# Whole PixArt residual block (four-layer bidirectional minGRU and ternary FFN), raw Bass with a time-ordered planner and per-engine queues

A Trainium2 kernel in raw Bass, reviewed for correctness before it was run.

## The reference

~~~python
import numpy as np
import jax
import jax.numpy as jnp
def _softmax(x, axis=-1):
    return jax.nn.softmax(x, axis=axis)
def _gelu(x):
    return jax.nn.gelu(x, approximate=True)
def _silu(x):
    return jax.nn.silu(x)
def _sigmoid(x):
    return jax.nn.sigmoid(x)
def _layernorm(x, axis=-1, eps=1e-05):
    m = jnp.mean(x, axis=axis, keepdims=True)
    v = jnp.var(x, axis=axis, keepdims=True)
    return (x - m) / jnp.sqrt(v + eps)
def _scatter_add(tgt, idx, src, axis=0):
    return tgt.at[idx].add(src)
def _segment_sum(src, seg, n):
    return jax.ops.segment_sum(src, seg, n)
kernel_name = 'mk_pixart_resid_d1_seqx_r2_48d257'
def setup_inputs(seed: int=0):
    np.random.seed(seed)
    _w = jnp.asarray
    def _rec_inputs():
        import jax
        import jax.numpy as jnp
        _rk = jax.random.key(seed)
        x = 7.22e-05 + 1 * jax.random.normal(jax.random.fold_in(_rk, 1), (8, 512, 512), jnp.float32)
        _lenS = 512 - jax.random.randint(jax.random.fold_in(_rk, 7), (8,), 0, max(1, 512 // 4) + 1, jnp.int32)
        _lenS2 = 512 - jax.random.randint(jax.random.fold_in(_rk, 8), (8,), 0, max(1, 512 // 4) + 1, jnp.int32)
        _ctx_1024P = jax.random.normal(jax.random.fold_in(_rk, 11), (8, 16, 512), jnp.float32)
        _ctx_1024c = jax.random.dirichlet(jax.random.fold_in(_rk, 511), 0.3 * jnp.ones((16,), jnp.float32), (8, 512))
        _ctx_1024t = jnp.einsum('bsk,bkd->bsd', _ctx_1024c, _ctx_1024P)
        _ctx_1024t = _ctx_1024t * jax.lax.rsqrt(jnp.mean(jnp.square(_ctx_1024t)) + 1e-12) * 0.953939
        ctx_1024 = 5.54337e-07 + 0.0180436 * (_ctx_1024t + 0.3 * jax.random.normal(jax.random.fold_in(_rk, 611), (8, 512, 512), jnp.float32))
        cond_1024 = 0.000192168 + 0.0182672 * jax.random.normal(jax.random.fold_in(_rk, 12), (8, 512), jnp.float32)
        return (x, ctx_1024, cond_1024)
    x, ctx_1024, cond_1024 = _rec_inputs()
    def _L0_xcond_setup():
        import jax, jax.numpy as jnp
        import numpy as np
        B, S, H, L = (4, 1024, 512, 4)
        CLAMP_LO, CLAMP_HI = (1e-08, 1.0 - 1e-08)
        LN_EPS = 1e-05
        def _linear_scan(a, b):
            def combine(left, right):
                al, bl = left
                ar, br = right
                return (ar * al, ar * bl + br)
            _, h = jax.lax.associative_scan(combine, (a, b), axis=1)
            return h
        def _mingru(x, Wz, bz, Wh, bh):
            z = jax.nn.sigmoid(jnp.einsum('bsi,hi->bsh', x, Wz) + bz)
            h_tilde = jnp.tanh(jnp.einsum('bsi,hi->bsh', x, Wh) + bh)
            a = jnp.clip(1.0 - z, CLAMP_LO, CLAMP_HI)
            return _linear_scan(a, z * h_tilde)
        def _layernorm(x, gamma, beta):
            mu = jnp.mean(x, axis=-1, keepdims=True)
            var = jnp.mean(jnp.square(x - mu), axis=-1, keepdims=True)
            return (x - mu) * jax.lax.rsqrt(var + LN_EPS) * gamma + beta
        def _stack(x, Wz, bz, Wh, bh, gamma, beta):
            h = x
            for i in range(L):
                h_new = _mingru(h, Wz[i], bz[i], Wh[i], bh[i])
                if i > 0:
                    h_new = h_new + h
                h = _layernorm(h_new, gamma, beta)
            return h
        key = jax.random.key(seed)
        ks = jax.random.split(key, 13)
        s = 1.0 / np.sqrt(H)
        u = lambda k, shape: jax.random.uniform(k, shape, jnp.float32, -s, s)
        return {'x': jax.random.normal(ks[0], (B, S, H), jnp.float32), 'fwd_Wz': u(ks[1], (L, H, H)), 'fwd_bz': u(ks[2], (L, H)), 'fwd_Wh': u(ks[3], (L, H, H)), 'fwd_bh': u(ks[4], (L, H)), 'bwd_Wz': u(ks[5], (L, H, H)), 'bwd_bz': u(ks[6], (L, H)), 'bwd_Wh': u(ks[7], (L, H, H)), 'bwd_bh': u(ks[8], (L, H)), 'fusion_W': u(ks[9], (H, 2 * H)), 'fusion_b': u(ks[10], (H,)), 'ln_gamma': jnp.ones((H,), jnp.float32), 'ln_beta': jnp.zeros((H,), jnp.float32)}
    _L0_xcond_all = _L0_xcond_setup()
    _L0_xcond_in = {k: v for k, v in _L0_xcond_all.items() if k in ('fusion_W', 'fusion_b', 'ln_gamma', 'ln_beta')}
    del _L0_xcond_all
    def _L0_ffn_setup():
        import jax, jax.numpy as jnp
        import numpy as np
        EPS = 1e-06
        LN_EPS = 1e-05
        def _absmean_core(W):
            gamma = jnp.mean(jnp.abs(W)) + EPS
            Ws = W / gamma
            Wq = jnp.sign(Ws) * jnp.minimum(jnp.round(jnp.abs(Ws)), 1.0)
            return (Wq, gamma)
        @jax.custom_vjp
        def absmean(W):
            return _absmean_core(W)[0]
        def _absmean_fwd(W):
            Wq, gamma = _absmean_core(W)
            return (Wq, gamma)
        def _absmean_bwd(gamma, g):
            return (g / gamma,)
        absmean.defvjp(_absmean_fwd, _absmean_bwd)
        def layernorm(x, w, b, eps=LN_EPS):
            mu = jnp.mean(x, axis=-1, keepdims=True)
            var = jnp.mean((x - mu) ** 2, axis=-1, keepdims=True)
            return (x - mu) * jax.lax.rsqrt(var + eps) * w + b
        key = jax.random.key(seed)
        k1, k2, k3 = jax.random.split(key, 3)
        d, h = (512, 2048)
        B, T = (8, 1024)
        return {'x': jax.random.normal(k1, (B, T, d), jnp.float32), 'W_fc': jax.random.normal(k2, (h, d), jnp.float32), 'ln_w': jnp.ones((h,), jnp.float32), 'ln_b': jnp.zeros((h,), jnp.float32), 'W_proj': jax.random.normal(k3, (d, h), jnp.float32)}
    _L0_ffn_all = _L0_ffn_setup()
    _L0_ffn_in = {k: v for k, v in _L0_ffn_all.items() if k in ('W_fc', 'ln_w', 'ln_b', 'W_proj')}
    del _L0_ffn_all
    return {'x': x, 'ctx_1024': ctx_1024, 'cond_1024': cond_1024, 'L0_xcond_fusion_W': _L0_xcond_in['fusion_W'], 'L0_xcond_fusion_b': _L0_xcond_in['fusion_b'], 'L0_xcond_ln_gamma': _L0_xcond_in['ln_gamma'], 'L0_xcond_ln_beta': _L0_xcond_in['ln_beta'], 'L0_ffn_W_fc': _L0_ffn_in['W_fc'], 'L0_ffn_ln_w': _L0_ffn_in['ln_w'], 'L0_ffn_ln_b': _L0_ffn_in['ln_b'], 'L0_ffn_W_proj': _L0_ffn_in['W_proj']}
def reference(x, ctx_1024, cond_1024, L0_xcond_fusion_W, L0_xcond_fusion_b, L0_xcond_ln_gamma, L0_xcond_ln_beta, L0_ffn_W_fc, L0_ffn_ln_w, L0_ffn_ln_b, L0_ffn_W_proj):
    import jax
    import jax.numpy as jnp
    def _L0_xcond_ref(x, fwd_Wz, fwd_bz, fwd_Wh, fwd_bh, bwd_Wz, bwd_bz, bwd_Wh, bwd_bh, fusion_W, fusion_b, ln_gamma, ln_beta):
        import jax, jax.numpy as jnp
        import numpy as np
        B, S, H, L = (4, 1024, 512, 4)
        CLAMP_LO, CLAMP_HI = (1e-08, 1.0 - 1e-08)
        LN_EPS = 1e-05
        def _linear_scan(a, b):
            def combine(left, right):
                al, bl = left
                ar, br = right
                return (ar * al, ar * bl + br)
            _, h = jax.lax.associative_scan(combine, (a, b), axis=1)
            return h
        def _mingru(x, Wz, bz, Wh, bh):
            z = jax.nn.sigmoid(jnp.einsum('bsi,hi->bsh', x, Wz) + bz)
            h_tilde = jnp.tanh(jnp.einsum('bsi,hi->bsh', x, Wh) + bh)
            a = jnp.clip(1.0 - z, CLAMP_LO, CLAMP_HI)
            return _linear_scan(a, z * h_tilde)
        def _layernorm(x, gamma, beta):
            mu = jnp.mean(x, axis=-1, keepdims=True)
            var = jnp.mean(jnp.square(x - mu), axis=-1, keepdims=True)
            return (x - mu) * jax.lax.rsqrt(var + LN_EPS) * gamma + beta
        def _stack(x, Wz, bz, Wh, bh, gamma, beta):
            h = x
            for i in range(L):
                h_new = _mingru(h, Wz[i], bz[i], Wh[i], bh[i])
                if i > 0:
                    h_new = h_new + h
                h = _layernorm(h_new, gamma, beta)
            return h
        h_fwd = _stack(x, fwd_Wz, fwd_bz, fwd_Wh, fwd_bh, ln_gamma, ln_beta)
        h_bwd = _stack(jnp.flip(x, axis=1), bwd_Wz, bwd_bz, bwd_Wh, bwd_bh, ln_gamma, ln_beta)
        h_bwd = jnp.flip(h_bwd, axis=1)
        h_comb = jnp.concatenate([h_fwd, h_bwd], axis=-1)
        return jnp.einsum('bsi,hi->bsh', h_comb, fusion_W) + fusion_b
    def _L0_ffn_ref(x, W_fc, ln_w, ln_b, W_proj):
        import jax, jax.numpy as jnp
        import numpy as np
        EPS = 1e-06
        LN_EPS = 1e-05
        def _absmean_core(W):
            gamma = jnp.mean(jnp.abs(W)) + EPS
            Ws = W / gamma
            Wq = jnp.sign(Ws) * jnp.minimum(jnp.round(jnp.abs(Ws)), 1.0)
            return (Wq, gamma)
        @jax.custom_vjp
        def absmean(W):
            return _absmean_core(W)[0]
        def _absmean_fwd(W):
            Wq, gamma = _absmean_core(W)
            return (Wq, gamma)
        def _absmean_bwd(gamma, g):
            return (g / gamma,)
        absmean.defvjp(_absmean_fwd, _absmean_bwd)
        def layernorm(x, w, b, eps=LN_EPS):
            mu = jnp.mean(x, axis=-1, keepdims=True)
            var = jnp.mean((x - mu) ** 2, axis=-1, keepdims=True)
            return (x - mu) * jax.lax.rsqrt(var + eps) * w + b
        h = jnp.einsum('btd,hd->bth', x, absmean(W_fc))
        h = jax.nn.gelu(h, approximate=False)
        h = layernorm(h, ln_w, ln_b)
        return jnp.einsum('bth,dh->btd', h, absmean(W_proj))
    x = x + _L0_xcond_ref(_layernorm(x, axis=-1), ctx_1024, cond_1024, ctx_1024, cond_1024, ctx_1024, cond_1024, ctx_1024, cond_1024, L0_xcond_fusion_W, L0_xcond_fusion_b, L0_xcond_ln_gamma, L0_xcond_ln_beta)
    x = x + _L0_ffn_ref(_layernorm(x, axis=-1), L0_ffn_W_fc, L0_ffn_ln_w, L0_ffn_ln_b, L0_ffn_W_proj)
    return x
_drawn_inputs = setup_inputs
def setup_inputs(seed=0):
    import zlib
    import numpy as np
    out = dict(_drawn_inputs(seed))
    spreads = {'L0_xcond_ln_gamma': (1.0, 0.2),
     'L0_xcond_ln_beta': (0.0, 0.1),
     'L0_ffn_ln_w': (1.0, 0.2),
     'L0_ffn_ln_b': (0.0, 0.1)}
    factors = {}
    for name, (base, spread) in spreads.items():
        noise = np.random.default_rng([zlib.crc32(name.encode()), seed]).standard_normal(out[name].shape)
        drawn = base * np.exp(spread * noise) if base else spread * noise
        out[name] = jnp.asarray(drawn.astype(out[name].dtype))
    for name, factor in factors.items():
        out[name] = (out[name] * factor).astype(out[name].dtype)
    return out
~~~

## The kernel

A first version; none has passed the check yet.

The kernel computes the full block in one launch. Phase one normalises x and runs the four bidirectional minGRU layers as 56 jobs pitched T apart, and phase two runs fusion, GELU, layer norm and the ternary projections in 32 units pitched U apart. A Python heap of planned times fixes each engine's instruction order. Every op lists the ops it depends on, and the queue turns these into semaphore waits. Phase two's buffers reuse phase one's SBUF, and hi/lo float32r splits keep the matmuls close to fp32.

~~~python
import heapq
from contextlib import ExitStack
import concourse.bass as bass
from concourse import mybir
F32 = mybir.dt.float32
F32R = mybir.dt.float32r
ALU = mybir.AluOpType
ACT = mybir.ActivationFunctionType
AX_X = mybir.AxisListType.X
RADD = bass.bass_isa.ReduceOp.add
NB = 8
S = 512
HID = 2048
L = 4
KC = 4
EPS = 1e-5
T = 12.4
U = 20.0
class Op:
    def __init__(self, fn, waits, sem):
        self.fn, self.waits, self.sem = fn, waits, sem
        self.at = None
        self.used = False
class Queues:
    def __init__(self, engines):
        self.order = {e: [] for e in engines}
    def add(self, eng, fn, waits, sem=None):
        flat, todo = [], list(waits)
        while todo:
            w = todo.pop()
            if isinstance(w, (list, tuple)):
                todo += w
            elif w is not None:
                flat.append(w)
        for o in flat:
            o.used = True
        op = Op(fn, flat, sem)
        self.order[eng].append(op)
        return op
    def count(self):
        total = {}
        for eng, ops in self.order.items():
            for o in ops:
                if o.used or o.sem:
                    name = o.sem or eng
                    total[name] = total.get(name, 0) + (16 if o.sem else 1)
                    o.at = (name, total[name])
        return total
    def emit(self, eng, e, sems):
        seen = {}
        for o in self.order[eng]:
            need = {}
            for w in o.waits:
                name, value = w.at
                need[name] = max(need.get(name, 0), value)
            for name, value in need.items():
                if seen.get(name, 0) < value:
                    e.wait_ge(sems[name], value)
                    seen[name] = value
            last = o.fn(e)
            if o.at:
                last.then_inc(sems[o.at[0]], 16 if o.sem else 1)
class Ring:
    def __init__(self, n, first=None):
        self.n, self.i = n, 0
        self.free = [first] * n
    def take(self):
        i = self.i % self.n
        self.i += 1
        w = self.free[i]
        assert w != "held", "a buffer is taken before its release is planned"
        self.free[i] = "held"
        return i, w
    def give(self, i, *ops):
        self.free[i] = list(ops)
def pixart_block(nc, x, wt, cond, fwt, fb, gamma, beta, fct, lnw, lnb, pjt, out):
    hs = nc.dram_tensor("hs_scratch", [NB * 4, 128, 2, KC, 128], F32, kind="Internal").ap()
    q = Queues(["pe", "act", "dve", "pool", "sp"])
    ctx, p1, p2 = ExitStack(), ExitStack(), ExitStack()
    def sb(stack, name, shape, dt=F32):
        return stack.enter_context(nc.sbuf_tensor(name, shape, dt))
    def pe(fn, *w):
        return q.add("pe", fn, w)
    def act(fn, *w):
        return q.add("act", fn, w)
    def dve(fn, *w):
        return q.add("dve", fn, w)
    def pool(fn, *w):
        return q.add("pool", fn, w)
    def dma(sem, fn, *w):
        return q.add("sp", fn, w, sem=sem)
    heap = []
    def at(t, fn):
        heapq.heappush(heap, (t, len(heap) + at.n, fn))
        at.n += 1000
    at.n = 0
    ident = sb(ctx, "ident", [128, 128])
    nhalf = sb(ctx, "nhalf", [128, 4])
    tiny = sb(ctx, "tiny", [128, 1])
    condt = sb(ctx, "condt", [128, L, KC])
    gam = sb(ctx, "gam", [128, KC])
    bet = sb(ctx, "bet", [128, KC])
    asum = sb(ctx, "asum", [128, 32])
    ssum = sb(ctx, "ssum", [128, 2])
    tot = sb(ctx, "tot", [128, 2])
    th = sb(ctx, "th", [128, 2])
    nth = sb(ctx, "nth", [128, 2])
    NST = 4
    bn = sb(ctx, "bn", [128, NST, 4, 6])
    mv = sb(ctx, "mv", [128, NST, 4, 2])
    ve = sb(ctx, "ve", [128, NST, 4])
    rs = sb(ctx, "rs", [128, NST, 4])
    nb = sb(ctx, "nb", [128, NST, 4])
    stg = sb(ctx, "stg", [128, 512])
    xbuf = sb(ctx, "xbuf", [128, 4, 512])
    WH, WL, AH, AL = [], [], [], []
    for l in range(L):
        WH.append(sb(p1, f"WH{l}", [128, KC, 512], F32R))
        WL.append(sb(p1, f"WL{l}", [128, KC, 512], F32R))
    for s in range(4):
        AH.append(sb(p1, f"AH{s}", [128, KC, S], F32R))
        AL.append(sb(p1, f"AL{s}", [128, KC, S], F32R))
    H = [sb(p1, f"H{s}", [128, KC, S]) for s in range(4)]
    ntok = [sb(p1, f"ntok{i}", [128, 4, 512]) for i in range(2)]
    zb = [sb(p1, f"zb{i}", [128, S]) for i in range(2)]
    hb = [sb(p1, f"hb{i}", [128, S]) for i in range(2)]
    ab = [sb(p1, f"ab{i}", [128, S]) for i in range(2)]
    fin = sb(p1, "fin", [128, KC, S])
    p1.close()
    FUH = sb(p2, "FUH", [128, 8, 512], F32R)
    FUL = sb(p2, "FUL", [128, 8, 512], F32R)
    FCA = sb(p2, "FCA", [128, 2, HID], F32R)
    hch = [sb(p2, f"hch{i}", [128, 8, 128], F32R) for i in range(2)]
    hcl = [sb(p2, f"hcl{i}", [128, 8, 128], F32R) for i in range(2)]
    PJ = sb(p2, "PJ", [128, 16, 512], F32R)
    FCB = sb(p2, "FCB", [128, 2, HID], F32R)
    hc = [sb(p2, f"hc{i}", [128, 8, 128]) for i in range(2)]
    xr = [sb(p2, f"xr{i}", [128, 512]) for i in range(2)]
    xf = [sb(p2, f"xf{i}", [128, 512]) for i in range(2)]
    xh = [sb(p2, f"xh{i}", [128, 4, 128], F32R) for i in range(2)]
    xl = [sb(p2, f"xl{i}", [128, 4, 128], F32R) for i in range(2)]
    wrow = sb(p2, "wrow", [128, HID])
    uth = [sb(p2, f"uth{i}", [128, 4, 128], F32R) for i in range(4)]
    utl = [sb(p2, f"utl{i}", [128, 4, 128], F32R) for i in range(4)]
    g = [sb(p2, f"g{i}", [128, HID]) for i in range(2)]
    x1 = [sb(p2, f"x1{i}", [128, 512]) for i in range(3)]
    n1 = [sb(p2, f"n1{i}", [128, 512]) for i in range(2)]
    fbb = sb(p2, "fbb", [128, 512])
    ob = [sb(p2, f"ob{i}", [128, 512]) for i in range(2)]
    cB = sb(p2, "cB", [128, 512])
    lnbt = sb(p2, "lnbt", [128, 16])
    bh = [sb(p2, f"bh{i}", [128, 2, 128], F32R) for i in range(2)]
    p2.close()
    PS = [ctx.enter_context(nc.psum_tensor(f"ps{i}", [128, 512], F32)) for i in range(8)]
    c_id0 = pool(lambda e: e.memset(ident[:], 0.0))
    c_id = pool(lambda e: e.affine_select(out=ident[:], in_=ident[:], compare_op=ALU.not_equal, fill=1.0,
                                          base=0, pattern=[[-1, 128]], channel_multiplier=1), c_id0)
    c_nh = pool(lambda e: e.memset(nhalf[:], -0.5))
    c_tiny = pool(lambda e: e.memset(tiny[:], 1e-8))
    x_v = x.rearrange("b (i p) d -> b p i d", p=128)
    fct_v = fct.rearrange("(k p) (c n) -> p k c n", p=128, n=512)
    pjt_v = pjt.rearrange("(k p) n -> p k n", p=128)
    fwt_v = fwt.rearrange("(k p) n -> p k n", p=128)
    jobs = [(0, 0, 0), (1, 0, 0), (0, 0, 1), (0, 1, 1), (1, 0, 1), (1, 1, 1)]
    for b in range(0, NB, 2):
        jobs += [(b, 0, 2), (b, 1, 2), (b + 1, 0, 2), (b + 1, 1, 2), (b, 0, 3), (b, 1, 3), (b + 1, 0, 3)]
        if b + 2 < NB:
            jobs += [(b + 2, 0, 0), (b + 1, 1, 3), (b + 2, 0, 1), (b + 3, 0, 0), (b + 2, 1, 1),
                     (b + 3, 0, 1), (b + 3, 1, 1)]
        else:
            jobs += [(b + 1, 1, 3)]
    base = {j: T * k for k, j in enumerate(jobs)}
    END = T * len(jobs)
    gate = Ring(3)
    t1r = Ring(3)
    t2r = Ring(2)
    stat = Ring(NST)
    ntr = Ring(2)
    chr_ = Ring(2)
    a_rdy, h_rdy = [None] * 4, [None] * 4
    a_used, h_used = [None] * 4, [None] * 4
    mm_done = {}
    t1_done = {}
    hs_done = {}
    last_of = {}
    fin_free = [None]
    ld_x = {0: dma("d_xb", lambda e: e.dma_start(xbuf[:], x_v[0]))}
    raw = [H[1], H[2], H[3], fin]
    w_ld = []
    for l in range(L):
        w_ld.append(dma(f"d_w{l}", lambda e, l=l: e.dma_start(raw[l][:], wt[l].rearrange("(k p) n -> p k n", p=128))))
        if l == 0:
            ld_c = dma("d_c0", lambda e: e.dma_start(condt[:], cond))
            ld_g = dma("d_c1", lambda e: e.dma_start(gam[:], gamma))
            ld_b = dma("d_c2", lambda e: e.dma_start(bet[:], beta))
    w_rdy = [None] * L
    def split_w(l):
        hi = dve(lambda e: e.tensor_copy(WH[l][:], raw[l][:]), w_ld[l])
        lo = dve(lambda e: e.tensor_tensor(WL[l][:], raw[l][:], WH[l][:].bitcast(F32), ALU.subtract), hi)
        w_rdy[l] = [hi, lo]
        if l < 3:
            h_used[l + 1] = [lo]
        else:
            fin_free[0] = [lo]
    for l in range(L):
        at(-7.5 if l == 0 else 1 + 2.5 * (l - 1), lambda l=l: split_w(l))
    def inv_std(r, lo, hi, aggr, want_nb):
        o = dve(lambda e: e.tensor_scalar(ve[:, r, lo:hi], mv[:, r, lo:hi, 1], EPS, None, ALU.add), aggr)
        o = pool(lambda e: e.tensor_tensor(rs[:, r, lo:hi], ve[:, r, lo:hi], nhalf[:, lo:hi], ALU.pow), o, c_nh)
        return o
    def minus_mean(r, lo, hi, rso):
        return dve(lambda e: e.scalar_tensor_tensor(nb[:, r, lo:hi], mv[:, r, lo:hi, 0], -1.0, rs[:, r, lo:hi],
                                                    ALU.mult, ALU.mult), rso)
    def back(t, step, nbuf, ready, consume, after):
        def one(m):
            bk, free = t2r.take()
            def f(e):
                for i in range(4):
                    r = e.transpose(PS[6 + bk][:, i * 128:(i + 1) * 128], ntok[nbuf][:, i, m * 128:(m + 1) * 128], ident[:])
                return r
            o = pe(f, ready, free, c_id)
            last_of["pe"] = o
            consume(t + step * m + .3, m, bk, o)
            if m == KC - 1:
                ntr.give(nbuf, o)
                after()
        for m in range(KC):
            at(t + step * m, lambda m=m: one(m))
    def xhat(b, K):
        s = 2 * (b % 2)
        st = {}
        def load():
            ld_x[b] = dma("d_xb", lambda e: e.dma_start(xbuf[:], x_v[b]), st_x["used"])
        def a():
            r, free = stat.take()
            st["r"] = r
            ag = []
            for i in range(4):
                o = dve(lambda e, i=i: e.bn_stats(bn[:, r, i, :], xbuf[:, i, :]), ld_x[b], free)
                ag.append(dve(lambda e, i=i: e.bn_aggr(mv[:, r, i, :], bn[:, r, i, :]), o))
            st["inv"] = inv_std(r, 0, 4, ag, False)
        def n():
            r = st["r"]
            nbuf, free = ntr.take()
            nrm = [dve(lambda e, i=i: e.tensor_scalar(ntok[nbuf][:, i, :], xbuf[:, i, :], mv[:, r, i, 0:1], rs[:, r, i:i + 1],
                                                      ALU.subtract, ALU.mult), st["inv"], free) for i in range(4)]
            stat.give(r, nrm[-1])
            st_x["used"] = nrm[-1]
            a_rdy[s] = []
            back(K - 6.5, 1.3, nbuf, nrm, consume, lambda: None)
        def consume(t, m, bk, op):
            def h():
                hi = act(lambda e: e.activation(AH[s][:, m, :], PS[6 + bk][:], ACT.Copy), op, a_used[s])
                lo = dve(lambda e: e.tensor_tensor(AL[s][:, m, :], PS[6 + bk][:], AH[s][:, m, :].bitcast(F32),
                                                   ALU.subtract), hi)
                a_rdy[s] += [hi, lo]
                t2r.give(bk, hi, lo)
            at(t, h)
        if b > 0:
            at(K - 22, load)
        at(K - 13, a)
        at(K - 9.5, n)
    st_x = {"used": None}
    def tail(b, d, l, K, k1, step1, k2, step2):
        s = 2 * (b % 2) + d
        st = {"nrm": []}
        evs = []
        def t1(pr):
            if pr == 0:
                st["r"], st["free"] = stat.take()
            r = st["r"]
            got = []
            for i in (2 * pr, 2 * pr + 1):
                bk, free = t1r.take()
                def f(e, i=i, bk=bk):
                    for m in range(KC):
                        o = e.transpose(PS[3 + bk][:, m * 128:(m + 1) * 128], H[s][:, m, i * 128:(i + 1) * 128], ident[:])
                    return o
                t = pe(f, state[(b, d, l)], free, c_id)
                got.append((i, bk, t))
            if pr == 1:
                h_used[s] = [t]
                t1_done[(b, d, l)] = t
            at(K + k1 + step1 * pr + .5, lambda: stats(pr, got))
        def stats(pr, got):
            r = st["r"]
            ag = []
            for i, bk, t in got:
                o = dve(lambda e, i=i, bk=bk: e.bn_stats(bn[:, r, i, :], PS[3 + bk][:]), t, st["free"])
                ag.append(dve(lambda e, i=i: e.bn_aggr(mv[:, r, i, :], bn[:, r, i, :]), o))
            inv = inv_std(r, 2 * pr, 2 * pr + 2, ag, True)
            at(K + k1 + step1 * pr + 2.2, lambda: norm(pr, got, ag, inv))
        def norm(pr, got, ag, inv):
            r = st["r"]
            nbo = minus_mean(r, 2 * pr, 2 * pr + 2, inv)
            if pr == 0:
                st["nt"], st["ntfree"] = ntr.take()
            for i, bk, t in got:
                o = act(lambda e, i=i, bk=bk: e.activation(ntok[st["nt"]][:, i, :], PS[3 + bk][:], ACT.Identity,
                                                           bias=nb[:, r, i:i + 1], scale=rs[:, r, i:i + 1]),
                        nbo, inv, t, ag, st["ntfree"])
                st["nrm"].append(o)
                t1r.give(bk, o)
            if pr == 1:
                stat.give(r, *st["nrm"])
                if l < 3:
                    a_rdy[s], h_rdy[s] = [], []
                back(K + k2, step2, st["nt"], st["nrm"], consume, lambda: None)
        def consume(t, m, bk, op):
            def h():
                dst = fin if l == 3 else H[s]
                ev = act(lambda e: e.activation(dst[:, m, :], PS[6 + bk][:], ACT.Identity, bias=bet[:, m:m + 1],
                                                scale=gam[:, m:m + 1]), op, ld_g, ld_b, fin_free[0] if l == 3 else None)
                evs.append(ev)
                last_of["act"] = ev
                t2r.give(bk, ev)
                if l < 3:
                    h_rdy[s].append(ev)
                    if m % 2:
                        at(t + .7, lambda: halves(m))
                elif m == KC - 1:
                    at(t + .7, store)
            at(t, h)
        def halves(m):
            sl = slice(m - 1, m + 1)
            hi = dve(lambda e: e.tensor_copy(AH[s][:, sl, :], H[s][:, sl, :]), evs[m - 1], evs[m], a_used[s])
            lo = dve(lambda e: e.tensor_tensor(AL[s][:, sl, :], H[s][:, sl, :], AH[s][:, sl, :].bitcast(F32),
                                               ALU.subtract), hi)
            a_rdy[s] += [hi, lo]
        def store():
            st_ = [dma(f"d_xs{i}", lambda e, i=i: e.dma_start(hs[b * 4 + i, :, d, :, :], fin[:, :, i * 128:(i + 1) * 128]),
                       evs) for i in range(4)]
            fin_free[0] = st_
            hs_done[(b, d)] = st_
        at(K + k1, lambda: t1(0))
        at(K + k1 + step1, lambda: t1(1))
    state = {}
    def job(b, d, l):
        s = 2 * (b % 2) + d
        K = base[(b, d, l)]
        if l == 0:
            state[(b, 0, 0)], state[(b, 1, 0)] = [], []
        else:
            state[(b, d, l)] = []
        def mm(m):
            bk, free = gate.take()
            def f(e):
                steps = [(w, a, k) for k in range(KC) for w, a in ((WH[l], AH[s]), (WH[l], AL[s]), (WL[l], AH[s]))]
                for j, (w, a, k) in enumerate(steps):
                    r = e.matmul(PS[bk][:], w[:, k, m * 128:(m + 1) * 128], a[:, k, :], start=(j == 0),
                                 stop=(j == len(steps) - 1))
                return r
            o = pe(f, a_rdy[s], w_rdy[l], free)
            if m == KC - 1:
                a_used[s] = [o]
                mm_done[(b, d, l)] = o
            at(K + 2.6 * m + 2.6, lambda: gates(m, bk, o))
        def gates(m, bk, o):
            c, free = chr_.take()
            t = K + 2.6 * m + 2.6
            sg = act(lambda e: e.activation(zb[c][:], PS[bk][:], ACT.Sigmoid, bias=condt[:, l, m:m + 1]), o, free, ld_c)
            tn = act(lambda e: e.activation(hb[c][:], PS[bk][:], ACT.Tanh, bias=condt[:, l, m:m + 1]), o)
            gate.give(bk, tn)
            at(t + .6, lambda: keep(m, c, sg, tn))
        def keep(m, c, sg, tn):
            t = K + 2.6 * m + 2.6
            aa = dve(lambda e: e.scalar_tensor_tensor(ab[c][:], zb[c][:], 1.0, tiny[:, 0:1].broadcast_to([128, S]),
                                                      ALU.subtract, ALU.max, reverse0=True), sg, c_tiny)
            vv = pool(lambda e: e.tensor_tensor(hb[c][:], zb[c][:], hb[c][:], ALU.mult), sg, tn)
            at(t + 2.4, lambda: scan(m, c, aa, vv))
        def scan(m, c, aa, vv):
            t = K + 2.6 * m + 2.6
            if l == 0:
                for dd in range(2):
                    tgt = 2 * (b % 2) + dd
                    rv = slice(None, None, -1) if dd else slice(None)
                    sc = dve(lambda e, tgt=tgt, rv=rv: e.tensor_tensor_scan(H[tgt][:, m, :][:, rv], ab[c][:, rv], hb[c][:, rv],
                                                                            0.0, ALU.mult, ALU.add), aa, vv, h_used[tgt])
                    state[(b, dd, 0)].append(sc)
                    last_of["dve"] = sc
                chr_.give(c, sc)
                return
            rv = slice(None, None, -1) if d else slice(None)
            sc = dve(lambda e: e.tensor_tensor_scan(zb[c][:, rv], ab[c][:, rv], hb[c][:, rv], 0.0, ALU.mult, ALU.add), aa, vv)
            at(t + 3.1, lambda: resid(m, c, sc))
        def resid(m, c, sc):
            r = pool(lambda e: e.tensor_tensor(H[s][:, m, :], H[s][:, m, :], zb[c][:], ALU.add), sc, h_rdy[s], a_rdy[s])
            state[(b, d, l)].append(r)
            last_of["pool"] = r
            chr_.give(c, r)
        for m in range(KC):
            at(K + 2.6 * m, lambda m=m: mm(m))
        if l == 0:
            tail(b, 0, 0, K, 15.1, 2.6, 22.4, 1.3)
            tail(b, 1, 0, K, 20.3, 2.6, 27.7, 1.3)
        else:
            tail(b, d, l, K, 17.7, 2.6, 27.0, 1.3)
    for j in jobs:
        if j[2] == 0:
            xhat(j[0], base[j])
        job(*j)
    pieces = [(0, k, c) for k in range(4) for c in range(4)] + [(1, k, 0) for k in range(16)]
    def src(w, k, c):
        return fct_v[:, k, c, :] if w == 0 else pjt_v[:, k, :]
    sums = []
    stg_free = [None]
    def abs_load(n):
        w, k, c = pieces[n]
        ld = dma("d_st4", lambda e: e.dma_start(stg[:], src(w, k, c)), stg_free[0])
        at(38 + n * 10.0, lambda: abs_sum(n, ld))
    def abs_sum(n, ld):
        a = act(lambda e: e.activation(stg[:], stg[:], ACT.Abs, accum_out=asum[:, n:n + 1]), ld)
        sums.append(a)
        stg_free[0] = [a]
    for n in range(32):
        at(32 + n * 10.0, lambda n=n: abs_load(n))
    thr = []
    def totals():
        r = [dve(lambda e, w=w: e.reduce_sum(ssum[:, w:w + 1], asum[:, 16 * w:16 * w + 16], axis=AX_X), sums) for w in range(2)]
        t = pool(lambda e: e.partition_all_reduce(tot[:], ssum[:], 128, RADD), r)
        o = dve(lambda e: e.tensor_scalar(th[:], tot[:], 1.0 / (512 * HID), 1e-6, ALU.mult, ALU.add), t)
        o1 = dve(lambda e: e.tensor_scalar(nth[:], th[:], -0.5, None, ALU.mult), o)
        o2 = dve(lambda e: e.tensor_scalar(th[:], th[:], 0.5, None, ALU.mult), o1)
        thr.extend([o1, o2])
    at(380, totals)
    srcb = Ring(5)
    sbuf5 = [xbuf[:, i, :] for i in range(4)] + [stg[:]]
    fu_rdy, fc_rdy, pj_rdy = [], [], []
    mask = [sb_[:] for sb_ in ()]
    def late(f):
        return f()
    def prep(t, ap, free_ops, work):
        def ld():
            i, free = srcb.take()
            w = [free if free is not None else [st_x["used"], sums[-1]]]
            o = dma(f"d_st{i}", lambda e: e.dma_start(sbuf5[i], ap), *w)
            at(t, lambda: go(i, o))
        def go(i, o):
            last = work(sbuf5[i], o, free_ops())
            srcb.give(i, last)
        at(t - 5, ld)
    def fuse_w(k):
        def work(buf, ld, free):
            hi = dve(lambda e: e.tensor_copy(FUH[:, k, :], buf), ld, free)
            lo = dve(lambda e: e.tensor_tensor(FUL[:, k, :], buf, FUH[:, k, :].bitcast(F32), ALU.subtract), hi)
            fu_rdy.extend([hi, lo])
            return lo
        return work
    def ternary(w, dst, rdy):
        def work(buf, ld, free):
            a = dve(lambda e: e.tensor_scalar(dst, buf, th[:, w:w + 1], None, ALU.is_gt), ld, free, thr)
            o = dve(lambda e: e.scalar_tensor_tensor(dst, buf, nth[:, w:w + 1], dst.bitcast(F32), ALU.is_lt, ALU.subtract,
                                                     reverse1=True), a)
            rdy.append(o)
            return o
        return work
    pl1 = [(NB - 1, 1, 1), (NB - 1, 0, 1), (NB - 2, 1, 1)]
    for k in range(8):
        prep(END - 8 * T + 8 + 5.0 * k, fwt_v[:, k, :], lambda: [mm_done[j] for j in pl1], fuse_w(k))
    for k in range(2):
        for c in range(4):
            prep(END - 4 * T + 4 + 3.0 * (4 * k + c), fct_v[:, k, c, :], lambda: [mm_done[(NB - 1, 1, 2)]],
                 ternary(0, FCA[:, k, c * 512:(c + 1) * 512], fc_rdy))
    for k in range(16):
        prep(END - 2 * T + 4 + 1.8 * k, pjt_v[:, k, :], lambda: [mm_done[(NB - 2, 1, 3)], mm_done[(NB - 2, 0, 3)]],
             ternary(1, PJ[:, k, :], pj_rdy))
    for k in range(2):
        for c in range(4):
            prep(END + 8 + 1.5 * (4 * k + c), fct_v[:, 2 + k, c, :], lambda: [mm_done[(NB - 1, 0, 3)]],
                 ternary(0, FCB[:, k, c * 512:(c + 1) * 512], fc_rdy))
    NU = NB * 4
    V0 = END + U + 4
    last_mm = (NB - 1, 1, 3)
    hcr, xrr, x1r, n1r, xhr = Ring(2), Ring(2), Ring(3), Ring(2), Ring(2)
    fubank, pjbank, t1bank = Ring(1), Ring(1), Ring(1)
    fcbank = Ring(2)
    t2bank = Ring(3)
    gr, ur, obr, hlr = Ring(2), Ring(4), Ring(2), Ring(2)
    rows = {}
    outs = []
    def quiet():
        return [last_of["pe"], last_of["act"], last_of["dve"], last_of["pool"]]
    def load_rows():
        rows["fbb"] = dma("d_fb", lambda e: e.dma_start(fbb[:], fb.partition_broadcast(128)), last_of["pool"], last_of["dve"],
                          mm_done[last_mm])
        rows["w"] = dma("d_row", lambda e: e.dma_start(wrow[:], lnw.partition_broadcast(128)), t1_done[(NB - 2, 1, 3)])
    at(END + 6, load_rows)
    def load_b():
        rows["b"] = dma("d_lnb", lambda e: e.dma_start(lnbt[:], lnb), hs_done[(NB - 1, 1)], quiet())
    at(END + 34, load_b)
    def bias_row():
        bk, free = pjbank.take()
        ring = Ring(2, quiet() + [rows["b"]])
        for k in range(16):
            i, fr = ring.take()
            hi = dve(lambda e, k=k, i=i: e.tensor_copy(bh[i][:, 0, :], lnbt[:, k:k + 1].broadcast_to([128, 128])), rows["b"], fr,
                     hs_done[(NB - 1, 1)])
            lo = dve(lambda e, k=k, i=i: e.tensor_tensor(bh[i][:, 1, :], lnbt[:, k:k + 1].broadcast_to([128, 128]),
                                                         bh[i][:, 0, :].bitcast(F32), ALU.subtract), hi)
            def f(e, k=k, i=i):
                e.matmul(PS[1][:], bh[i][:, 0, :], PJ[:, k, :], start=(k == 0), stop=False)
                return e.matmul(PS[1][:], bh[i][:, 1, :], PJ[:, k, :], start=False, stop=(k == 15))
            m = pe(f, hi, lo, pj_rdy, free)
            ring.give(i, m)
        o = act(lambda e: e.activation(cB[:], PS[1][:], ACT.Copy), m)
        rows["cB"] = o
        pjbank.give(bk, o)
    at(END + 44, bias_row)
    def unit(u):
        V = V0 + U * u
        b = u // 4
        st = {}
        def load():
            i, free = hcr.take()
            w = [mm_done[last_mm]] if u < 2 else []
            st["hc"] = i
            st["ld"] = dma(f"d_hc{i}", lambda e: e.dma_start(hc[i][:], hs[u].rearrange("p d m t -> p (d m) t")), free,
                           hs_done[(b, 0)], hs_done[(b, 1)], *w)
            i2, free = xrr.take()
            st["xr"] = i2
            st["ldx"] = dma(f"d_x{i2}", lambda e: e.dma_start(xr[i2][:], x[b, (u % 4) * 128:(u % 4 + 1) * 128, :]), free, *w)
        def split():
            i, free = hlr.take()
            st["hl"] = i
            w = [mm_done[last_mm]] if u < 2 else []
            hi = dve(lambda e: e.tensor_copy(hch[i][:], hc[st["hc"]][:]), st["ld"], free, w)
            lo = dve(lambda e: e.tensor_tensor(hcl[i][:], hc[st["hc"]][:], hch[i][:].bitcast(F32), ALU.subtract), hi)
            hcr.give(st["hc"], lo)
            st["split"] = [hi, lo]
        def addx():
            j = st["xr"]
            st["xf"] = pool(lambda e: e.tensor_tensor(xf[j][:], xr[j][:], fbb[:], ALU.add), st["ldx"], rows["fbb"], free_xf[j])
        def fuse():
            bk, free = fubank.take()
            i = st["hl"]
            def f(e):
                n = 0
                for k in range(8):
                    for a, w in ((hch, FUH), (hch, FUL), (hcl, FUH)):
                        r = e.matmul(PS[0][:], a[i][:, k, :], w[:, k, :], start=(n == 0), stop=(n == 23))
                        n += 1
                return r
            o = pe(f, st["split"], fu_rdy, free, quiet() if u == 0 else None)
            hlr.give(i, o)
            st["fuse"] = o
        def resid():
            i, free = x1r.take()
            st["x1"] = i
            j = st["xr"]
            w = quiet() if u < 3 else []
            o = dve(lambda e: e.tensor_tensor(x1[i][:], PS[0][:], xf[j][:], ALU.add), st["fuse"], st["xf"], free, w)
            fubank.give(0, o)
            free_xf[j] = o
            xrr.give(j, st["xf"])
            r, free = stat.take()
            st["r1"] = r
            o = dve(lambda e: e.bn_stats(bn[:, r, 0, :], x1[i][:]), o, free)
            o = dve(lambda e: e.bn_aggr(mv[:, r, 0, :], bn[:, r, 0, :]), o)
            st["inv1"] = inv_std(r, 0, 1, [o], False)
        def norm():
            i, r = st["x1"], st["r1"]
            j, free = n1r.take()
            st["n1"] = j
            w = quiet() if u < 2 else []
            st["nrm"] = dve(lambda e: e.tensor_scalar(n1[j][:], x1[i][:], mv[:, r, 0, 0:1], rs[:, r, 0:1], ALU.subtract,
                                                      ALU.mult), st["inv1"], free, w)
            stat.give(r, st["nrm"])
        def t1():
            bk, free = t1bank.take()
            j = st["n1"]
            def f(e):
                for m in range(4):
                    o = e.transpose(PS[2][:, m * 128:(m + 1) * 128], n1[j][:, m * 128:(m + 1) * 128], ident[:])
                return o
            o = pe(f, st["nrm"], free, quiet() if u == 0 else None)
            n1r.give(j, o)
            st["t1"] = o
        def t1out():
            i, free = xhr.take()
            st["xh"] = i
            w = t1_done[(NB - 2, 0, 3)] if u < 2 else None
            hi = act(lambda e: e.activation(xh[i][:].rearrange("p a t -> p (a t)"), PS[2][:], ACT.Copy), st["t1"], free, w)
            lo = dve(lambda e: e.tensor_tensor(xl[i][:].rearrange("p a t -> p (a t)"), PS[2][:],
                                               xh[i][:].rearrange("p a t -> p (a t)").bitcast(F32), ALU.subtract), hi)
            t1bank.give(0, hi, lo)
            st["xhl"] = [hi, lo]
        def addc():
            i = st["x1"]
            st["xc"] = pool(lambda e: e.tensor_tensor(x1[i][:], x1[i][:], cB[:], ALU.add), st["nrm"], rows["cB"])
        def fc(n):
            bk, free = fcbank.take()
            i = st["xh"]
            def f(e):
                c = 0
                for k in range(4):
                    wk = FCA[:, k, n * 512:(n + 1) * 512] if k < 2 else FCB[:, k - 2, n * 512:(n + 1) * 512]
                    for a in (xh, xl):
                        r = e.matmul(PS[3 + bk][:], a[i][:, k, :], wk, start=(c == 0), stop=(c == 7))
                        c += 1
                return r
            o = pe(f, st["xhl"], fc_rdy, free, quiet() if u == 0 else None)
            if n == 3:
                xhr.give(i, o)
            at(V + 5.1 + 1.7 * n + 1.75, lambda: gelu(n, bk, o))
        def gelu(n, bk, o):
            if n == 0:
                st["g"], st["gfree"] = gr.take()
                st["r2"], st["sfree"] = stat.take()
                st["bn"] = []
            i, r = st["g"], st["r2"]
            w = quiet() if u < 2 else None
            a = act(lambda e: e.activation(g[i][:, n * 512:(n + 1) * 512], PS[3 + bk][:], ACT.Gelu), o, st["gfree"], w)
            fcbank.give(bk, a)
            st["bn"].append(dve(lambda e: e.bn_stats(bn[:, r, n, :], g[i][:, n * 512:(n + 1) * 512]), a, st["sfree"]))
            if n == 3:
                o = dve(lambda e: e.bn_aggr(mv[:, r, 0, :], bn[:, r, :, :]), st["bn"])
                st["ag2"] = o
                st["inv2"] = inv_std(r, 0, 1, [o], False)
        def scale(n):
            i, r = st["g"], st["r2"]
            sl = slice(n * 512, (n + 1) * 512)
            o = dve(lambda e: e.scalar_tensor_tensor(g[i][:, sl], g[i][:, sl], mv[:, r, 0, 0:1], wrow[:, sl],
                                                     ALU.subtract, ALU.mult), st["ag2"], st["bn"], rows["w"])
            st.setdefault("sc", []).append(o)
        def t2(n):
            bk, free = t2bank.take()
            i = st["g"]
            def f(e):
                for m in range(4):
                    c = n * 512 + m * 128
                    o = e.transpose(PS[5 + bk][:, m * 128:(m + 1) * 128], g[i][:, c:c + 128], ident[:])
                return o
            o = pe(f, st["sc"][n], free, quiet() if u == 0 else None)
            if n == 3:
                gr.give(i, o)
            at(t2k[n] + V + .3, lambda: t2out(n, bk, o))
        def t2out(n, bk, o):
            j, free = ur.take()
            w = quiet() if u == 0 else None
            hi = act(lambda e: e.activation(uth[j][:].rearrange("p a t -> p (a t)"), PS[5 + bk][:], ACT.Copy), o, free, w)
            lo = dve(lambda e: e.tensor_tensor(utl[j][:].rearrange("p a t -> p (a t)"), PS[5 + bk][:],
                                               uth[j][:].rearrange("p a t -> p (a t)").bitcast(F32), ALU.subtract), hi)
            t2bank.give(bk, hi, lo)
            st[("ut", n)] = (j, [hi, lo])
        def proj(n):
            if n == 0:
                bk, st["pfree"] = pjbank.take()
            j, rdy = st[("ut", n)]
            def f(e):
                for m in range(4):
                    for a in (uth, utl):
                        r = e.matmul(PS[1][:], a[j][:, m, :], PJ[:, 4 * n + m, :], start=(n == 0 and m == 0 and a is uth),
                                     stop=(n == 3 and m == 3 and a is utl))
                return r
            o = pe(f, rdy, pj_rdy, st["pfree"])
            ur.give(j, o)
            st["pj"] = o
        def final():
            i, free = obr.take()
            r, k = st["r2"], st["x1"]
            o = dve(lambda e: e.scalar_tensor_tensor(ob[i][:], PS[1][:], rs[:, r, 0:1], x1[k][:], ALU.mult, ALU.add),
                    st["pj"], st["inv2"], st["xc"], free, [hs_done[(NB - 1, 1)]] if u < 2 else None)
            pjbank.give(0, o)
            stat.give(r, o)
            x1r.give(k, o)
            d = dma(f"d_o{i}", lambda e: e.dma_start(out[b, (u % 4) * 128:(u % 4 + 1) * 128, :], ob[i][:]), o)
            obr.give(i, d)
            outs.append(d)
        t2k = [25.0, 25.05, 33.9, 35.6]
        pjk = [32.1, 33.8, 35.5, 37.2]
        at(max(V - 32, END + .5 + .01 * u), load)
        at(max(V - 26, END + 2), split)
        at(V - 20, fuse)
        at(V - 17, addx)
        at(V - 14.8, resid)
        at(V - 11, norm)
        at(V - 8, t1)
        at(V - 7.6, t1out)
        at(V - 2, addc) if u > 1 else at(END + 60 + u, addc)
        for n in range(4):
            at(V + 5.1 + 1.7 * n, lambda n=n: fc(n))
            at(V + 14.5 + .6 * n, lambda n=n: scale(n))
            at(V + t2k[n], lambda n=n: t2(n))
            at(V + pjk[n], lambda n=n: proj(n))
        at(V + 39.2, final)
    free_xf = [None, None]
    for u in range(NU):
        unit(u)
    while heap:
        heapq.heappop(heap)[2]()
    totals_ = q.count()
    sems = {n: ctx.enter_context(nc.semaphore("s_" + n)) for n in totals_}
    block = ctx.enter_context(nc.Block())
    @block.tensor
    def _(e):
        q.emit("pe", e, sems)
    @block.scalar
    def _(e):
        q.emit("act", e, sems)
    @block.vector
    def _(e):
        q.emit("dve", e, sems)
    @block.gpsimd
    def _(e):
        q.emit("pool", e, sems)
    @block.sync
    def _(e):
        q.emit("sp", e, sems)
        for name, value in totals_.items():
            if name.startswith("d_"):
                e.wait_ge(sems[name], value)
    ctx.close()
def kernel(**inputs):
    import numpy as _np
    import concourse.bacc as _bacc
    from concourse import mybir as _mybir
    from concourse.bass_utils import run_bass_kernel_spmd as _run
    a = {k: _np.asarray(v) for k, v in inputs.items()}
    cols = lambda v: v.reshape(-1, 128).T
    data = {
        "x": a["x"],
        "wt": a["ctx_1024"][:L].transpose(0, 2, 1),
        "cond": a["cond_1024"][:L].reshape(L, KC, 128).transpose(2, 0, 1),
        "fwt": a["L0_xcond_fusion_W"].T,
        "fb": a["L0_xcond_fusion_b"],
        "gamma": cols(a["L0_xcond_ln_gamma"]),
        "beta": cols(a["L0_xcond_ln_beta"]),
        "fct": a["L0_ffn_W_fc"].T,
        "lnw": a["L0_ffn_ln_w"],
        "lnb": cols(a["L0_ffn_ln_b"]),
        "pjt": a["L0_ffn_W_proj"].T,
    }
    nc = _bacc.Bacc("TRN2", target_bir_lowering=False, num_devices=1)
    arrays, args = {}, []
    for name, v in data.items():
        v = _np.ascontiguousarray(v)
        arrays[f"in_{name}"] = v
        args.append(nc.dram_tensor(f"in_{name}", v.shape, _mybir.dt.from_np(v.dtype), kind="ExternalInput").ap())
    o = nc.dram_tensor("out_0", (NB, S, 512), _mybir.dt.float32, kind="ExternalOutput").ap()
    pixart_block(nc, *args, o)
    r = _run(nc, [arrays], core_ids=[0])
    return r.results[0]["out_0"]
~~~

## The check

The check is the build for the chip, then a run in the instruction-level simulator with its race detector on. The run must end, and the outputs must be finite and agree with the reference within bounds. The ways it can end:

A. it passes
B. a data race: two accesses to the same memory (SBUF, PSUM or DRAM) that nothing orders, a PSUM bank conflict among them
C. a semaphore race: a wait that different increments can meet, or an increment or clear that is not ordered with a wait and can change what the wait sees
D. deadlock or hang: instructions wait on each other for ever, whether the build finds the cycle, the simulator stops, or the run times out
E. NaN or inf turns up in an output or on the way
F. wrong values: finite, but they differ from the reference by more than the check allows
G. a read of memory that was never written or still holds another tile's data, or an access out of bounds
H. the build refuses the kernel: no space, an operand or instruction that the hardware rules do not allow, or a check of the builder such as low-precision accumulation
I. the chip stops the program with an error

## The review, before the run

**How the ordering works.** `Queues.add` flattens `waits` when the op is planned. An op therefore waits only for ops already planned, so no wait cycle can form. The price is that a list still incomplete, or a `None`, at planning time silently drops a dependency. Planned times are thus the correctness argument and need numbers. With T = 12.4 there are 56 jobs and END = 694.4.

**xbuf (least trusted).** There is one `xbuf`, filled per batch by `load`, which waits on `st_x["used"]`. That value starts as None and is set in `n()`.
- For b=0, K=0: `a` is planned at -13 and `n` at `K - 9.5` = -9.5.
- For b=1, K=12.4: `at(K - 22, load)` gives -9.6.
- So `load` for x[1] is popped before `n` for x[0]. `st_x["used"]` is None and the DMA carries no wait.
- SP issues x[0], W0, cond, gamma, beta, W1, W2, W3, then x[1], with no wait among them. Two 1 MiB DMAs write the same 8 KiB per partition with nothing ordering them.
- DVE's `bn_stats` and normalisation of x[0] are also unordered against the second write. Per the Trainium skill's DMA page, sharing a queue does not order two DMAs.
- Both DMAs increment `d_xb`, so DVE's wait for 16 can also be met by a mixture of the two transfers' increments.
- Later batches are safe: x[2] loads at K13-22, long after `n(1)` at 2.9, and b=3 loads at K13+15.2, after `n(2)` at K13-9.5.

**a_rdy for layer 1, forward.** The layer-0 d=0 tail has k2 = 22.4. Its back-transposes fall at K+22.4, 23.7, 25.0 and 26.3, and `halves` at K+24.7 and K+27.3.
- Job (0,0,1) starts two slots later, at K+24.8. Its `mm(0)` sees only the first `halves` and reads `AH[0][:, 2:4]`, which still holds the normalised x.
- PE order puts that read before the transposes that `halves(3)` depends on, so this is stale data, not a race. The m=0 gates would be wrong but finite.
- The same two-slot gap recurs for (2,0,1), (3,0,1) and later pairs. Other transitions are at least three slots (37.2) apart, beyond 32.6.

**Checked and found safe.**
- Ring assertions: `gate`, `chr_`, `t1r`, `t2r`, `ntr`, `stat`, `srcb` and the phase-two rings all release before the retake. For example `ntr` d0 gives at K+26.3 and the next take is K+27.7; `x1r` holds 54 of 60.
- SBUF: phase one is 196 KiB plus about 11.5 KiB persistent; phase two is 64 bytes larger. This is tight but under 208 KiB.
- Aliases: FUH/FUL over W0–W1 wait on the last layer-1 `mm_done`; FCA over W2 on (7,1,2); PJ over AH0–AL1 on both (6,·,3) jobs; FCB on (7,0,3); `wrow` on `t1_done`; `ob`, `lnbt` and `bh` on `hs_done`.
- PSUM: gates use banks 0–2, forward transposes 3–5, back transposes 6–7. Phase two takes them over behind `quiet()`, whose last pool op covers the gates.
- `hb` is written by Tanh without its own ring wait, but it follows Sigmoid on ACT, which has one.
- `fin` and `d_xs*`: the next evacuation waits on all four stores.
- `d_st4` is shared, but the first `prep` waits on `sums[-1]`.
- The layer-0 scans wait on `h_used`, which is set by the previous user's last transpose or by `split_w`; only `H[0]` in batch 0 has no previous user.
- Numerics: the hi/lo products and the folding of `rs` after the projection are algebraically right.

**Order of failure.** No build refusal stands out. The second xbuf DMA is issued at the very start, before any compute finishes, so the overlapping writes should be reported first. A semaphore report on `d_xb` is the main alternative, and the stale layer-1 operand comes later as wrong values.

A 0.02, B 0.63, C 0.19, D 0.01, E 0.01, F 0.08, G 0.01, H 0.04, I 0.01

Forecast: B

## The result

The version failed with a data race.

~~~text
RaceCondition: Single-core race (core 0)
WRITE(xbuf) without proper synchronization with prior op WRITE(xbuf) that updates s_d_xb to 16, but this WRITE only waited on s_d_xb >= 0. Both are SDMA packets (numbered per (queue, engine) ring, over the whole run, in the order their producers registered them): prior is packets on HWDGE queue of SP (qSPDynamicHW) engines 0,1,2,3,4,5,6,7,8,9,10,11,12,13,14,15 (#0 on engine 0); current is packets on HWDGE queue of SP (qSPDynamicHW) engines 0,1,2,3,4,5,6,7,8,9,10,11,12,13,14,15 (#8 on engine 0): same ring (engine 0), but no packet from #0 up to (not including) #8 carries DMB or WB, and a bit on [cut]
Prior Instruction I-17655 :  SP DMACopy out=[dt.float32@xbuf_set:[[2048, 128], [512, 4], [1, 512]]] in=[dt.float32@in_x_set:[[512, 128], [65536, 4], [1, 512]]] queue=qSPDynamicHW mode=Copy oob_is_err=True cce_op=AluOpType.bypass single_packet=False ant_dge_precooked=True  update:S[s_d_xb]+=16
Current Instruction I-17663 :  SP DMACopy out=[dt.float32@xbuf_set:[[2048, 128], [512, 4], [1, 512]]] in=[dt.float32@in_x_set+262144:[[512, 128], [65536, 4], [1, 512]]] queue=qSPDynamicHW mode=Copy oob_is_err=True cce_op=AluOpType.bypass single_packet=False ant_dge_precooked=True  update:S[s_d_xb]+=16
~~~

## The repair

A later version passed the same check. Against the failing version:

~~~diff
--- before.py
+++ after.py
@@ -246,18 +246,21 @@
                                                       ALU.subtract, ALU.mult), st["inv"], free) for i in range(4)]
             stat.give(r, nrm[-1])
             st_x["used"] = nrm[-1]
-            a_rdy[s] = []
+            a_rdy[s] = None
+            st["a"] = []
             back(K - 6.5, 1.3, nbuf, nrm, consume, lambda: None)
         def consume(t, m, bk, op):
             def h():
                 hi = act(lambda e: e.activation(AH[s][:, m, :], PS[6 + bk][:], ACT.Copy), op, a_used[s])
                 lo = dve(lambda e: e.tensor_tensor(AL[s][:, m, :], PS[6 + bk][:], AH[s][:, m, :].bitcast(F32),
                                                    ALU.subtract), hi)
-                a_rdy[s] += [hi, lo]
+                st["a"] += [hi, lo]
+                if m == KC - 1:
+                    a_rdy[s] = st["a"]
                 t2r.give(bk, hi, lo)
             at(t, h)
         if b > 0:
-            at(K - 22, load)
+            at(K - 21, load)
         at(K - 13, a)
         at(K - 9.5, n)
     st_x = {"used": None}
@@ -276,6 +279,7 @@
                     for m in range(KC):
                         o = e.transpose(PS[3 + bk][:, m * 128:(m + 1) * 128], H[s][:, m, i * 128:(i + 1) * 128], ident[:])
                     return o
+                assert len(state[(b, d, l)]) == KC
                 t = pe(f, state[(b, d, l)], free, c_id)
                 got.append((i, bk, t))
             if pr == 1:
@@ -304,7 +308,7 @@
             if pr == 1:
                 stat.give(r, *st["nrm"])
                 if l < 3:
-                    a_rdy[s], h_rdy[s] = [], []
+                    a_rdy[s], st["a"] = None, []
                 back(K + k2, step2, st["nt"], st["nrm"], consume, lambda: None)
         def consume(t, m, bk, op):
             def h():
@@ -315,7 +319,6 @@
                 last_of["act"] = ev
                 t2r.give(bk, ev)
                 if l < 3:
-                    h_rdy[s].append(ev)
                     if m % 2:
                         at(t + .7, lambda: halves(m))
                 elif m == KC - 1:
@@ -326,7 +329,9 @@
             hi = dve(lambda e: e.tensor_copy(AH[s][:, sl, :], H[s][:, sl, :]), evs[m - 1], evs[m], a_used[s])
             lo = dve(lambda e: e.tensor_tensor(AL[s][:, sl, :], H[s][:, sl, :], AH[s][:, sl, :].bitcast(F32),
                                                ALU.subtract), hi)
-            a_rdy[s] += [hi, lo]
+            st["a"] += [hi, lo]
+            if m == KC - 1:
+                a_rdy[s], h_rdy[s] = st["a"], evs
         def store():
             st_ = [dma(f"d_xs{i}", lambda e, i=i: e.dma_start(hs[b * 4 + i, :, d, :, :], fin[:, :, i * 128:(i + 1) * 128]),
                        evs) for i in range(4)]
@@ -350,6 +355,7 @@
                     r = e.matmul(PS[bk][:], w[:, k, m * 128:(m + 1) * 128], a[:, k, :], start=(j == 0),
                                  stop=(j == len(steps) - 1))
                 return r
+            assert a_rdy[s] and w_rdy[l], "operands are not planned yet"
             o = pe(f, a_rdy[s], w_rdy[l], free)
             if m == KC - 1:
                 a_used[s] = [o]
@@ -391,8 +397,8 @@
         for m in range(KC):
             at(K + 2.6 * m, lambda m=m: mm(m))
         if l == 0:
-            tail(b, 0, 0, K, 15.1, 2.6, 22.4, 1.3)
-            tail(b, 1, 0, K, 20.3, 2.6, 27.7, 1.3)
+            tail(b, 0, 0, K, 15.1, 2.6, 20.3, .8)
+            tail(b, 1, 0, K, 20.3, 2.6, 25.6, 1.3)
         else:
             tail(b, d, l, K, 17.7, 2.6, 27.0, 1.3)
     for j in jobs:
~~~

## Which parts matter

Each of these was run through the same check:

- only the part of the repair at lines 279 to 279 (from `t = pe(f, state[(b, d, l)], free, c_id)`) of the failing version: failed with a data race, as before
- only the part of the repair at lines 353 to 395 (from `o = pe(f, a_rdy[s], w_rdy[l], free)`) of the failing version: failed with a data race, as before
- the repair without its part at lines 279 to 279 (from `t = pe(f, state[(b, d, l)], free, c_id)`) of the failing version: passed the check
- the repair without its part at lines 353 to 395 (from `o = pe(f, a_rdy[s], w_rdy[l], free)`) of the failing version: failed with a data race ("RaceCondition: Single-core race (core 0) / WRITE(AH0) without proper synchronization with prior op READ(AH0) which is PE instruction #171, but this WRITE is only synchronized with PE instructions through #168. / Prior Instruction I-246 :  PE Matmult out=[dt.float32@ps2_set:[[512, 128], [1, 512]]] in=[dt.float32r@AH0_set:[[2048, 128], [1, 512]], dt.float32r@WL1_set:[[2048, 128], [1, 128]]] start_tensor_calc=False stop_tensor_calc=False tile_size=(128, 128) tile_position=(0, 0) ")

## Why

**The fault.** Apart from the DMA waits at the end of the SP block, a wait in this kernel exists only if the op it names has already been planned when `Queues.add` is called. A `None` in the wait list is dropped by `elif w is not None`.

The load of batch b waits on `st_x["used"]`, which starts as `None` and is first set inside `n()` of batch 0. The planned times are:

- `at(K - 9.5, n)` for b=0, with K = 0, gives -9.5.
- `at(K - 22, load)` for b=1, whose job (1, 0, 0) is second in `jobs`, so K = 12.4, gives -9.6.

The heap pops the load 0.1 before `n()`. The x[1] DMA into the single `xbuf` therefore gets no wait at all.

**How the message follows.**
- The source `in_x_set+262144` is 512 × 512 elements on, which is batch 1.
- SP's first nine DMAs are x[0], W0, cond, gamma, beta, W1, W2, W3 and x[1]. That places x[1] eight after x[0], matching I-17655 against I-17663 and packet #0 against #8.
- `only waited on s_d_xb >= 0` is the absent wait.
- The tool reports the write against the write. The DVE reads of x[0] are equally unordered with the second write, but no printed text reports them.

**What removes it.** `at(K - 21, load)` moves the b=1 load to -8.6, after `n()` at -9.5, so `st_x["used"]` is the last normalisation of x[0]. That op comes after the other DVE reads of `xbuf` and depends, through `inv` and `bn_stats`, on the first DMA. This is a real ordering, and it also makes the counts 16 and 32 on `d_xb` unambiguous. It still rests on planned times, with a margin of 0.9, and no assert guards it.

The change of load time was not run by itself. It is the only line of the repair that touches `xbuf`, and the run without lines 353 to 395 no longer stops at `xbuf`.

**A second fault.** Job (0,0,1) starts at 24.8. With `k2` = 22.4 and step 1.3, `halves` for layer 0 forward is planned at 24.7 and 27.3, so `mm(0)` is planned with half its operands missing.

In the failing version this is a stale read of `AH[0][:, 2:4]`. In the repair without lines 353 to 395, `a_rdy[s]` is `None` until all operands are planned, so `mm(0)` has no operand wait at all, and the AH0 race appears.

The counts fit. Before that matmul PE has two `xhat` sets of 16 transposes, two jobs of 48 matmuls, two forward transposes of 16, and two back steps of 4, which makes 168. PE #171 is then the third matmul of `mm(0)`, with WL1 and AH0 at k = 0. It uses bank 2, because this is the ninth take of a three-slot ring. The writer is cut from the message. A write synchronised through #168 fits the first `halves`, which waits on the back step m = 1.

The new `20.3, .8` puts the last `halves` at 23.7, before 24.8, and that cures it. Publishing `a_rdy` only when complete, after resetting it to `None`, leaves `None` where an operand is missing. At the old times the assert on `a_rdy[s]` in `mm` would then stop the build; that combination was not run.

**What has no part in it.** The assert on `state` emits nothing, and the repair without it passed. Lines 353 to 395 alone left the first race in place.

**Not settled.** Whether the failing version with only `K - 21` would fail, and whether on values, is not run.

## On a chip

It could do harm: the Trainium skill's page "DMA: Bandwidth & Descriptors" says that DMAs on the same engine and queue are not ordered in their writes, and that two in flight on one semaphore can satisfy a wait early. By the code, x[1] may also overwrite x[0] before DVE has normalised it. About 4 MiB of weight loads are queued between the two, so how often it would bite is not shown, and no chip run is printed.

## The review in hindsight

The forecast was right, and so was the cause. The deciding step was comparing the two planned times: "`at(K - 22, load)` gives -9.6", against `n()` at -9.5, so that "`st_x["used"]` is None and the DMA carries no wait". It followed from first noting that `add` drops a `None` silently, which turns planned times into the correctness argument. Listing SP's queue from x[0] to x[1] gave nine DMAs, which agrees with the tool's #0 and #8.

The layer-1 finding also held up as a real defect, since the repair retimes the same tail. Its reading, "stale data, not a race", fits the failing version, where `mm(0)` still waits on the first `halves`. The AH0 race in the partial run comes from the changed publication of `a_rdy`, which removes that wait as well. No real flaw is shown in the review.

## What to carry to other kernels

Where a planner turns dependency lists into waits, check that each list is complete and not `None` at the moment the consumer is planned. Compute the planned times of producer and consumer for the first trips, where state starts empty and start-up jobs may be packed more tightly.
A single buffer refilled by DMA needs a wait or an explicit drain that covers, directly or through ops that depend on it, the last reader on every compute engine that reads it, and those readers must themselves depend on the earlier load, because issuing both loads from one queue does not order their writes.
An assert that operands are planned adds no instruction. In a planner that publishes a list only when complete, it can turn a dropped wait into a build error.
